# A change to a kernel

A Trainium2 kernel in raw Bass. Each change is traced through the code before it is run; then its result is given, and at the end why.

## The kernel

This version passes the check below. Parts that the changes do not touch are left out, as marked.

~~~python
from contextlib import ExitStack
import numpy as np
import concourse.bass as bass
from concourse import mybir
F32 = mybir.dt.float32
BF16 = mybir.dt.bfloat16
F32R = mybir.dt.float32r
ALU = mybir.AluOpType
ACT = mybir.ActivationFunctionType
AX = mybir.AxisListType
P = 128
D = 256
DC = D // P
T = 1024
KT = T // P
BANK = 512
EPS = 1e-5
FAR = -1e30
def wait(engine, sem, value):
    if not isinstance(value, int) or value > 0:
        engine.wait_ge(sem, value)
def tile_stats(nc, X, STATS, t):
    nc.vector.bn_stats(STATS[:, t, :], X[:, t, :])
def ln_begin(nc, dve, STATS, MEAN, var_ready):
# ... lines 25 to 33 left out
    nc.vector.scalar_tensor_tensor(out=VE, in0=DM, scalar=0.25, in1=VE, op0=ALU.mult, op1=ALU.add).then_inc(var_ready, 1)
# ... lines 35 to 66 left out
class DenseParts:
# ... lines 68 to 83 left out
    def load_piece(self, pool, parts, k):
        i, f, c, h = self.pieces[k]
        wait(pool, self.stored[k % 2], 16 * (k // 2))
# ... lines 87 to 89 left out
    def high_part(self, act, parts, k):
        act.wait_ge(self.raw_in[k % 2], 16 * (k // 2 + 1))
        self.nc.scalar.activation(parts[:, k % 2, 0, :], parts[:, k % 2, 1, :].bitcast(F32), ACT.Copy)\
            .then_inc(self.high_made, 1)
    def low_part(self, pool, parts, k):
        i, f, c, h = self.pieces[k]
        pool.wait_ge(self.high_made, k + 1)
        self.nc.gpsimd.tensor_tensor(parts[:, k % 2, 1, :], parts[:, k % 2, 1, :].bitcast(F32),
                                     parts[:, k % 2, 0, :].bitcast(F32), ALU.subtract).then_inc(self.low_made, 1)
        pool.wait_ge(self.low_made, k + 1)
        pool.dma_start(self.scratch[self.DOWN + 2 * f + i, :, :, c, h * self.COLS:(h + 1) * self.COLS],
                       parts[:, k % 2, :, :].bitcast(F32)).then_inc(self.stored[k % 2], 16)
class EarlyWeights:
    def __init__(self, nc, ctx, Wq, keys, down):
# ... lines 104 to 107 left out
        self.rows = ctx.enter_context(nc.sbuf_tensor("xnT_and_up", [P, DC, T], F32))
# ... lines 109 to 123 left out
def causal_attention(nc, x, X, STATS, MEAN, RS, B, Wq, Wk, Wv, ident, dense, early):
# ... lines 125 to 127 left out
    G = 4
# ... lines 129 to 132 left out
    KW = 62
    KM = KW + 2
# ... lines 135 to 138 left out
    GROUPS = [(g, c, kt) for g in range(2) for c in range(2) for kt in range(4 * (c + 1))]
    NG = len(GROUPS)
    NPT = 4
# ... lines 142 to 180 left out
    for at, u in enumerate(u for u in ORDER if u[0] != "v"):
# ... lines 182 to 190 left out
    with ExitStack() as ctx:
        def sb(name, shape, dt=F32):
            return ctx.enter_context(nc.sbuf_tensor(name, shape, dt))
        def sem(name):
            return ctx.enter_context(nc.semaphore(name))
# ... lines 196 to 203 left out
        PT = sb("probsT", [P, NPT, G, BANK])
# ... lines 205 to 221 left out
        stack_d = nc.dram_tensor("stack_scratch", [2, 2, KR, HH, T], F32).ap()
        max_d = nc.dram_tensor("max_scratch", [2, 2, 2, G * KT, P], F32).ap()
        x_in = sem("x0_in")
        later_in = [sem(f"x{b}_in") for b in range(1, B)]
# ... lines 226 to 263 left out
        def _(sp):
            def store_parts(n, units=range(4)):
# ... lines 266 to 268 left out
                for u in units:
                    side, c = divmod(u, 2)
                    sp.wait_ge(freed[False], NFREE[KF["p", n, u]])
                    rows = stack_d[n % 2, side, :, :, c * BANK:(c + 1) * BANK].rearrange("(d s) h t -> s d h t", s=3)
                    for s, part in enumerate((PARTS_Q, PARTS_K)[side]):
                        sp.dma_start(rows[s], PC[:, (4 * n + u) % 3, part, :].bitcast(F32)).then_inc(parts_stored[(4 * n + u) % 3], 16)
            def load_stacks(n, g):
# ... lines 276 to 281 left out
                for side, stack in enumerate((QS, KS)):
                    rows = stack_d[hf, side].rearrange("r (i e) t -> e r i t", e=2)
                    for e in range(2):
                        sp.dma_start(stack[64 * e:64 * e + KR, hf, 2 * g:2 * g + 2, :].bitcast(F32),
                                     rows[e, :, 2 * g:2 * g + 2]).then_inc(stacks_in[hf][g], 16)
# ... lines 287 to 290 left out
            def load_maxima(n, g):
                hf = n % 2
                sp.wait_ge(maxp_stored, 16 * (2 * n + g + 1))
                rows = max_d[hf, g].rearrange("s (i e t) q -> e s i (t q)", i=2, e=2)
# ... lines 295 to 373 left out
        def bank(k):
            return R[:, BANKS[FRONT[k]][0], :]
        @block.tensor
        def _(pe):
# ... lines 378 to 411 left out
            def score_rows(k, n, g, pr, i, e):
                hf, q = n % 2, 2 * g + pr
                rows = slice(64 * e, 64 * e + KW)
# ... lines 415 to 420 left out
                half = slice(64 * e, 64 * (e + 1))
# ... lines 422 to 433 left out
            def turn_maxima(k, n, g):
                pe.wait_ge(rowmax_ready, 2 * n + g + 1)
                bank_free(k)
                nc.tensor.transpose(bank(k)[0:G * KT, 0:P], NM[:, g, :], ident[:, :]).then_inc(front_done, 1)
# ... lines 438 to 443 left out
            front = {"x": turn_x, "w": values, "p": project, "m": score_rows, "t": turn_maxima, "o": turn_out}
            def scores(i, pr):
# ... lines 446 to 451 left out
                for e in range(2):
                    rows = slice(64 * e, 64 * e + KM)
# ... lines 454 to 457 left out
            def weigh(i):
                n, (g, c, kt) = i // NG, GROUPS[i % NG]
                if i in MASKED:
                    pe.wait_ge(masked, MASKED.index(i) + 1)
                else:
                    pe.wait_ge(probs_ready, 2 * i + 2)
                if kt == 0:
                    wait(pe, out_ready, phase(i))
# ... lines 466 to 479 left out
        def _(act):
            def copy_out(ph):
# ... lines 482 to 484 left out
                nc.scalar.activation(OS[:, ph % 2, :], PV[:, :], ACT.Copy).then_inc(out_ready, 1)
            def turn_x(k, n, t):
                act.wait_ge(front_done, k + 1)
                nc.scalar.activation(XT[:, :, t * P:(t + 1) * P], bank(k)[:, 0:D].rearrange("p (c t) -> p c t", c=DC),
                                     ACT.Copy).then_inc(freed[True], 1)
# ... lines 490 to 498 left out
            def project(k, n, u):
                at, uses = (4 * n + u) % 3, (4 * n + u) // 3
                wait(act, parts_stored[at], 16 * 3 * uses)
                act.wait_ge(front_done, k + 1)
                nc.scalar.activation(PC[:, at, 0, :], bank(k)[:, :], ACT.Copy).then_inc(rounded, 1)
            def exponential(i, pr):
# ... lines 505 to 507 left out
                if pr == 0:
                    wait(act, pv_done, i - NPT + 1)
# ... lines 510 to 524 left out
            for turned, raw in ((wq, WS[0]), (wk, WS[1])):
                for c in range(DC):
                    nc.scalar.activation(turned[:, c], raw[:, c], ACT.Copy).then_inc(weights_turned, 1)
            front = {"x": turn_x, "w": values, "p": project}
# ... lines 529 to 537 left out
        def _(dve):
# ... lines 539 to 577 left out
            def norm(b, t):
                at = KT * b + t
                nc.vector.tensor_scalar(XN[:, t % 2, :], X[:, at, :], MEAN[:, at:at + 1], RS[:, at:at + 1],
                                        ALU.subtract, ALU.mult).then_inc(xn_ready, 1)
# ... lines 582 to 588 left out
            def project(k, n, u):
                dve.wait_ge(rounded, SPLITS.index(("p", n, u)) + 1)
# ... lines 591 to 606 left out
            def turn_maxima(k, n, g):
                wait(dve, maxp_stored, 16 * (2 * n + g))
                dve.wait_ge(front_done, k + 1)
                turned = bank(k)[0:G * KT, 0:P]
                nc.vector.tensor_scalar(MP[:, 0, :], turned, -1.0, None, ALU.mult)
                dve.drain()
                nc.vector.scalar_tensor_tensor(out=MP[:, 1, :], in0=turned, scalar=-1.0, in1=MP[:, 0, :].bitcast(F32),
                                               op0=ALU.mult, op1=ALU.subtract).then_inc(freed[False], 1)
                dve.drain()
                dve.sem_inc(maxp_ready, 1)
            def add_out(k, ph):
# ... lines 618 to 623 left out
                nc.vector.tensor_tensor(ON[:, ph % 2], o[:, :, :, 0:HS], RZ[:, :, :].unsqueeze(3).to_broadcast([P, 4, G, HS]),
                                        ALU.mult).then_inc(freed[False], 1)
# ... lines 626 to 628 left out
                nc.vector.tensor_tensor(X[:, tiles, cols], X[:, tiles, cols],
                                        ON[:, ph % 2].rearrange("p t j d -> p t (j d)"), ALU.add).then_inc(outs_added, 1)
# ... lines 631 to 634 left out
            front = {"x": turn_x, "p": project, "m": row_max, "t": turn_maxima, "o": add_out}
# ... lines 636 to 653 left out
def expert_weights(nc, STATS, MEAN, RS, early, MT, DP, WQT, KB, ident, small_loads, up_load, dense):
    WQ, KY, DN = early.WQ, early.KY, early.rows_of
    NK, _, H, KD = KY.shape
# ... lines 657 to 662 left out
    with ExitStack() as ctx:
# ... lines 664 to 671 left out
        with nc.Block() as block:
# ... lines 673 to 681 left out
            def _(pe):
                def bank(n):
# ... lines 684 to 717 left out
            def _(dve):
# ... lines 719 to 733 left out
                for b in range(NB):
                    dve.wait_ge(high, b + 1)
                    ps = PS[(NC + b) % 4]
                    nc.vector.tensor_tensor(DP[:, b, 1, :, :], ps[:, 0:D].rearrange("p (c e) -> p c e", c=DC),
                                            DP[:, b, 0, :, :].bitcast(F32), ALU.subtract).then_inc(copied_dve, 1)
# ... lines 739 to 744 left out
            def _(act):
# ... lines 746 to 763 left out
                for c in range(DC):
                    act.wait_ge(filled, NC + NB + c + 1)
                    nc.scalar.activation(MT[:, 0, c, :], PS[(NC + NB + c) % 4][:, :], ACT.Copy).then_inc(high, 1)
def expert_ffn(nc, X, STATS, MEAN, RS, B, Wg, bg, Wu, bu, Wd, bd, up, ident, dense_w, early):
# ... lines 768 to 778 left out
    with ExitStack() as ctx:
        def sb(name, shape, dt=F32):
            return ctx.enter_context(nc.sbuf_tensor(name, shape, dt))
        def sem(name):
            return ctx.enter_context(nc.semaphore(name))
# ... lines 784 to 822 left out
        E = [ctx.enter_context(nc.psum_tensor(f"pair_exp{i}", [P, NE], F32)) for i in range(2)]
# ... lines 824 to 850 left out
        def front(k):
            m, i = divmod(k, 2 * TT)
            return m, i // 2 % 2, 2 * (i // 4) + i % 2
# ... lines 854 to 858 left out
        def ring(m):
            units = []
# ... lines 861 to 887 left out
        def _(pe):
# ... lines 889 to 912 left out
            def ring_unit(m, j):
                units = ring(m)
# ... lines 915 to 918 left out
                kind, n, t, a = units[j]
# ... lines 920 to 925 left out
            def dense_unit(bank, m, n):
                u = UNITS * m + n
                pe.wait_ge(slot_in[u % SLOTS], 16 * (u // SLOTS + 1))
                for c in range(DC):
                    for i, (a, b) in enumerate(PARTS):
                        mm = nc.tensor.matmul(bank[:, :], DW[:, u % SLOTS, a, c, :], XT[:, m % 2, b, c, :],
                                              start=(c + i == 0), stop=(c == DC - 1 and i == 2))
                return mm
            def dense(m):
                pe.wait_ge(x_split, TT * (m + 1))
                for e in range(NB):
# ... lines 937 to 940 left out
                    elif e < 4:
                        wait(pe, out_free, TT * (m - 1) + e + 1)
# ... lines 943 to 976 left out
            for k in range(4 * TT):
                m, kind, t = front(k)
                if k >= 2:
                    was = front(k - 2)
# ... lines 981 to 987 left out
        def _(pool):
            def pair_sums(m):
                for t in range(TT):
                    pool.wait_ge(sims_copied, TT * m + t + 1)
                    for h in range(H):
# ... lines 993 to 995 left out
                        wait(pool, masked, k - H + 1)
                        nc.gpsimd.tensor_tensor(A[:, h, :].rearrange("p (i j) -> p i j", i=NR),
                                                SM[:, m % 2, t, 0, h, 0:NR].unsqueeze(2).to_broadcast([P, NR, NK]),
                                                SM[:, m % 2, t, 1, h, :].unsqueeze(1).to_broadcast([P, NR, NK]),
                                                ALU.add).then_inc(a_ready, 1)
            def add_bias(m):
                pool.wait_ge(xn_ready, TT * (m + 1))
                xs = X[:, TT * m:TT * (m + 1), :]
                nc.gpsimd.tensor_tensor(xs, xs, bdr[:, :].unsqueeze(1).to_broadcast([P, TT, D]), ALU.add).then_inc(biased, 1)
# ... lines 1005 to 1011 left out
        def _(act):
            def copy_front(bank, m, kind, t):
                act.wait_ge(front_done, front_at(m, kind, t))
                if kind == 0:
                    nc.scalar.activation(XT[:, m % 2, 0, :, t * P:(t + 1) * P],
                                         bank[:, 0:D].rearrange("p (c t) -> p c t", c=DC), ACT.Copy)\
                      .then_inc(x_high, 1)
                else:
# ... lines 1020 to 1022 left out
                    nc.scalar.activation(SM[:, m % 2, t, :, :, :], bank[:, :], ACT.Copy).then_inc(sims_copied, 1)
            def silu(m, n):
# ... lines 1025 to 1027 left out
                else:
                    f = n - NB
                    wait(act, h_done, FB * m + f - 1)
# ... lines 1031 to 1035 left out
            def exp_pairs(m, t, h):
                T = TT * m + t
                act.wait_ge(a_ready, H * T + h + 1)
                if h < 2:
                    wait(act, summed, 3 * (T - 1) + h + 2)
# ... lines 1041 to 1046 left out
                if h == 1:
                    act.wait_ge(masked, H * T + 1)
                    act.wait_ge(rz_ready, m + 1)
                    wait(act, st_done, 2 * (TT * (m - 1) + t + 1))
                    nc.scalar.activation(S[:, t, :], E[0][:, :], ACT.Copy, scale=RZ[:, H * t:H * t + 1])\
# ... lines 1052 to 1055 left out
            def copies(m, kind, t):
                for j, (k, n, tile, _) in enumerate(ring(m)):
                    if k == kind and j // 4 == t:
                        copy_front(R[j % 2], n, "xs".index(kind), tile)
            for k in range(4 * TT):
                copy_front(R[k % 2], *front(k))
            act.wait_ge(weights_in, ALL_IN)
            exp_top(0)
            for k in range(TT * H):
                exp_pairs(0, k // H, k % H)
                for n in SILUS_AFTER.get(k, ()):
# ... lines 1067 to 1079 left out
        def _(dve):
            def norm(m, t):
                if t == 3:
                    dve.wait_ge(front_done, front_at(m, 0, 0))
                elif m:
                    dve.wait_ge(front_done, front_at(m - 1, 0, t or 3))
                at = TT * m + t
                nc.vector.tensor_scalar(XN[:, t % 3, :], X[:, at, :], MEAN[:, at:at + 1], RS[:, at:at + 1],
                                        ALU.subtract, ALU.mult).then_inc(xn_ready, 1)
            def split(bank, m, t):
                dve.wait_ge(x_high, TT * m + t + 1)
                x = XT[:, m % 2, :, :, t * P:(t + 1) * P]
                nc.vector.tensor_tensor(x[:, 1], bank[:, 0:D].rearrange("p (c t) -> p c t", c=DC), x[:, 0].bitcast(F32),
                                        ALU.subtract).then_inc(x_split, 1)
            def top_sims(m, t):
                wait(dve, masked, H * TT * m)
# ... lines 1096 to 1099 left out
            def candidates(m):
                dve.drain()
                shape = [P, TT * H, TOPK, TOPK]
                nc.vector.tensor_tensor(C[:, :, :, :], TOP[:, 0, :, :].unsqueeze(3).to_broadcast(shape),
                                        TOP[:, 1, :, :].unsqueeze(2).to_broadcast(shape), ALU.add)
# ... lines 1105 to 1108 left out
            def less_max(m):
                dve.drain()
                nc.vector.tensor_scalar(NMX[:, :], T8[:, :, 0], -1.0, None, ALU.mult)
                nc.vector.tensor_tensor(TD[:, :, :], T8[:, :, :], T8[:, :, 0:1].to_broadcast([P, TT * H, TOPK]), ALU.subtract)
                dve.drain()
                dve.sem_inc(td_ready, 1)
            def hidden(m, f):
                dve.wait_ge(u_done, FB * m + f + 1)
                dve.wait_ge(dg_free, ND * m + NB + f + 1)
                nc.vector.scalar_tensor_tensor(out=HT[:, f, :], in0=R[2 + f % 2][:, :], scalar=buc[:, f:f + 1],
                                               in1=GS[:, f % 2, :], op0=ALU.add, op1=ALU.mult).then_inc(h_done, 1)
            def top_sum(m):
                dve.wait_ge(e8_ready, m + 1)
                nc.vector.tensor_reduce(RZ[:, :], TD[:, :, :], AX.X, ALU.add)
# ... lines 1123 to 1125 left out
            def mask(m, t, h):
                T = TT * m + t
                dve.wait_ge(e_ready, H * T + h + 1)
                nc.vector.scalar_tensor_tensor(out=E[h % 2][:, :], in0=A[:, h, :],
                                               scalar=T8[:, H * t + h, TOPK - 1:TOPK], in1=E[h % 2][:, :],
                                               op0=ALU.is_ge, op1=ALU.mult).then_inc(masked, 1)
            def sum_up(m, t, h):
                T = TT * m + t
# ... lines 1134 to 1138 left out
                nc.vector.scalar_tensor_tensor(out=S[:, t, :], in0=E[h % 2][:, :], scalar=RZ[:, H * t + h:H * t + h + 1],
                                               in1=S[:, t, :], op0=ALU.mult, op1=ALU.add,
# ... lines 1141 to 1145 left out
            def rest_to_last(m):
                dve.drain()
                nc.vector.tensor_scalar(SUM[:, :], SUM[:, :], -1.0, float(H), ALU.mult, ALU.add)
                dve.drain()
                nc.vector.tensor_tensor(S[:, :, NE - 1], S[:, :, NE - 1], SUM[:, :], ALU.add).then_inc(s_ready, 1)
            def weigh(m, t, a):
# ... lines 1152 to 1154 left out
                j = [u[1:] for u in ring(m)].index((m, t, a))
                nc.vector.tensor_tensor(part, R[j % 2][:, :].rearrange("p (e t) -> p e t", e=4), part, ALU.mult)\
                  .then_inc(w_ready, 1)
            def add(m, t):
# ... lines 1159 to 1161 left out
                nc.vector.tensor_tensor(X[:, TT * m + t, :], X[:, TT * m + t, :], R[2 + t % 2][:, 0:D], ALU.add)\
# ... lines 1163 to 1167 left out
            def first_half(m):
# ... lines 1169 to 1171 left out
                for f in range(FB):
# ... lines 1173 to 1181 left out
                    if m + 2 < NM and f >= FB - 3:
                        norm(m + 2, f - (FB - 3))
            def second_half(m):
# ... lines 1185 to 1187 left out
                for t in range(TT):
# ... lines 1189 to 1191 left out
                    if t:
                        add(m, t - 1)
                    if t == 1 and m + 2 < NM:
                        norm(m + 2, 3)
                    for h in range(H) if more else ():
# ... lines 1197 to 1200 left out
                        if h == H - 2 and t == TT - 1:
                            add(m, t)
                if more:
                    rest_to_last(m + 1)
                else:
                    add(m, TT - 1)
                    stats(m)
            for t in range(3):
                norm(0, t)
            for t in range(TT):
                split(R[t % 2], 0, t)
                if t == 0:
                    norm(0, 3)
            for t in range(3):
                norm(1, t)
            for t in range(2):
                top_sims(0, t)
            norm(1, 3)
# ... lines 1219 to 1227 left out
            for t in range(3):
                norm(2, t)
            dve.wait_ge(weights_in, ALL_IN)
            top_sum(0)
            for k in range(TT * H):
                choose_head(0, k // H, k % H)
                for f in HIDDEN_AFTER.get(k, ()):
# ... lines 1235 to 1243 left out
            less_max(1)
            second_half(0)
            for m in range(1, NM):
                first_half(m)
                second_half(m)
def rotation_tables(T, hd):
    inv_freq = (1.0 / np.float32(10000.0) ** (np.arange(0, hd, 2, dtype=np.float32) / np.float32(hd))).astype(np.float32)
    ang = np.maximum(np.arange(T, dtype=np.float32) - 1, 0)[None, :] * inv_freq[:, None]
    cos, sin = np.cos(ang), np.sin(ang)
    root = float(hd) ** -0.25
    return ((root * np.concatenate([cos, cos])).astype(np.float32), (root * np.concatenate([-sin, sin])).astype(np.float32))
def rotary_attention(nc, X, STATS, MEAN, RS, B, Wq, Wk, Wv, Wo, cos_d, sin_d, ident, later):
    HD = Wq.shape[0]
    half = HD // 2
    NT = B * KT
    GROUPS = [(4 * g, 4) for g in range(NT // 4 - 1)] + [(NT - 4, 2), (NT - 2, 1), (NT - 1, 1)]
# ... lines 1260 to 1281 stand in the diff
    STEPS = NT + 3
    RING = [(kind, 0, i) for kind, i in FRONT_FIRST]
    for n in range(STEPS):
        RING = RING + y_units(n) + front_units(n) + turn_units(n)
    PLACE = {unit: j for j, unit in enumerate(RING)}
    with ExitStack() as ctx:
        def sb(name, shape, dt=F32):
            return ctx.enter_context(nc.sbuf_tensor(name, shape, dt))
        def sem(name):
            return ctx.enter_context(nc.semaphore(name))
        RAW = sb("w_raw", [P, 4, D])
        WT = sb("w_turned", [P, 3, DC, HD])
        WOT = sb("woT", [HD, D])
        COS = sb("cos_sb", [HD, T])
        SIN = sb("sin_sb", [HD, T])
        XN = sb("xn1", [P, 2, 2, D])
        XT = sb("xnT1", [P, DC, T])
        QK = sb("turned_qk", [HD, 2, 2, 2, T], F32R)
        RC = sb("rot_cos_part", [HD, 2, BANK])
        SW = sb("swapped_part", [HD, 2, BANK])
        V = sb("values1", [P, 2, KT, HD])
        PQ = sb("probs", [P, 2, T])
        PT = sb("probsT1", [P, 2, KT, 4 * P])
        OT = sb("outT1", [HD, 2, 4 * P])
# ... lines 1306 to 1309 left out
        R = [ctx.enter_context(nc.psum_tensor(f"ring1_{i}", [P, BANK], F32)) for i in range(3)]
        SC = [ctx.enter_context(nc.psum_tensor(f"scores1_{i}", [P, T], F32)) for i in range(2)]
        OP = ctx.enter_context(nc.psum_tensor("pv1", [P, BANK], F32))
        w_in = [sem(f"weight1_{n}_in") for n in "qkvo"]
        rot_in = sem("rotation_in")
# ... lines 1315 to 1320 left out
        rc_ready = sem("rc1_ready")
        sw_ready = sem("sw1_ready")
        sin_ready = sem("sin1_ready")
        rope_summed = sem("rope1_summed")
        rope_high = sem("rope1_high")
        rope_ready = sem("rope1_ready")
# ... lines 1327 to 1335 left out
        y_done = sem("y1_done")
        recip_ready = sem("recip1_ready")
        x_added = sem("x1_added")
        def loads(sp):
            for i, w in enumerate((Wq, Wk, Wv)):
                sp.dma_start(RAW[0:HD, i, :], w).then_inc(w_in[i], 16)
            sp.dma_start(RAW[:, 3, :].rearrange("p (a h) -> p a h", a=2), Wo.rearrange("(a p) h -> p a h", p=P))\
              .then_inc(w_in[3], 16)
            sp.dma_start(COS[:, :], cos_d).then_inc(rot_in, 16)
            sp.dma_start(SIN[:, :], sin_d).then_inc(rot_in, 16)
        ln_scales(nc, STATS, MEAN, RS, "a1", loads)
        block = ctx.enter_context(nc.Block())
        def bank_of(unit):
            return R[PLACE[unit] % 3]
        def x_count(b, i):
            return 4 * b + i + 1
        def r_count(kind, b, i):
# ... lines 1353 to 1358 stand in the diff
        @block.sync
        def _(sp):
            sp.wait_ge(w_ready, 4)
            later.load(sp, W1R)
            later.load_half(sp, W1R, 1)
        @block.tensor
        def _(pe):
            def freed(unit):
                if PLACE[unit] < 3:
                    pe.wait_ge(w_ready, 4)
                    return
                kind, b, i = RING[PLACE[unit] - 3]
                if kind == "x":
                    pe.wait_ge(xt_ready, x_count(b, i))
                elif kind in SIDES:
                    pe.wait_ge(sw_ready, 2 * r_count(kind, b, i))
# ... lines 1375 to 1380 left out
            def turn_x(unit):
# ... lines 1382 to 1384 left out
                for k in range(2):
                    for c in range(DC):
                        mm = nc.tensor.transpose(bank_of(unit)[:, (DC * k + c) * P:(DC * k + c + 1) * P],
                                                 XN[:, i % 2, k, c * P:(c + 1) * P], ident[:, :])
                mm.then_inc(x_done, 1)
            def project(unit):
# ... lines 1391 to 1393 left out
                for c in range(DC):
                    mm = nc.tensor.matmul(bank_of(unit)[:, :], WT[:, SIDES.index(kind), c, :],
                                          XT[:, c, i * BANK:(i + 1) * BANK], start=(c == 0), stop=(c == DC - 1))
                mm.then_inc(r_done, 1)
            def values(unit):
# ... lines 1399 to 1401 left out
                for t in range(4):
                    for c in range(DC):
                        mm = nc.tensor.matmul(bank_of(unit)[:, t * P:(t + 1) * P],
# ... lines 1405 to 1407 left out
            def front(unit):
                if unit[0] == "x":
                    turn_x(unit)
                elif unit[0] == "v":
                    values(unit)
                else:
                    project(unit)
            def scores(n):
                b, t = divmod(n, KT)
                pe.wait_ge(rope_ready, r_count("q", b, t // 4))
                wait(pe, exp_done, n - 1)
                for q in range(2):
                    pe.wait_ge(rope_ready, r_count("k", b, q))
                    for j, (of_q, of_k) in enumerate(PARTS):
                        mm = nc.tensor.matmul(SC[n % 2][:, q * BANK:(q + 1) * BANK],
                                              QK[:, of_q, 0, b % 2, t * P:(t + 1) * P],
                                              QK[:, of_k, 1, b % 2, q * BANK:(q + 1) * BANK], start=(j == 0), stop=(j == 2))
                mm.then_inc(scores_done, 1)
            def turn_probs(unit):
# ... lines 1427 to 1429 left out
                for k in range(4):
                    mm = nc.tensor.transpose(bank_of(unit)[:, k * P:(k + 1) * P],
                                             PQ[:, n % 2, (4 * i + k) * P:(4 * i + k + 1) * P], ident[:, :])
                mm.then_inc(t_done, 1)
            def weighted_values(g):
                start, size = GROUPS[g]
                b = start // KT
                pe.wait_ge(pt_ready, 2 * (start + size))
                pe.wait_ge(v_ready, v_count(b, 1))
                wait(pe, ot_ready, g)
                for k in range(KT):
                    mm = nc.tensor.matmul(OP[:, 0:size * P], V[:, b % 2, k, :], PT[:, g % 2, k, 0:size * P],
                                          start=(k == 0), stop=(k == KT - 1))
                mm.then_inc(pv_done, 1)
            def out_projection(unit):
                _, start, size = unit
# ... lines 1446 to 1448 left out
                for i in range(size):
                    at = start + i - GROUPS[g][0]
                    mm = nc.tensor.matmul(bank_of(unit)[:, i * D:(i + 1) * D], OT[:, g % 2, at * P:(at + 1) * P],
                                          WOT[:, :], start=True, stop=True)
                mm.then_inc(y_done, 1)
            for i in range(4):
                pe.wait_ge(w_in[i], 16)
                wait(pe, w_ready, i - 1)
# ... lines 1457 to 1459 left out
            for kind, i in FRONT_FIRST:
                front((kind, 0, i))
            for n in range(STEPS):
                if n < NT:
                    scores(n)
                for unit in y_units(n):
                    out_projection(unit)
                for unit in front_units(n):
                    front(unit)
                if n in PV_AT:
                    weighted_values(PV_AT[n])
                for unit in turn_units(n):
                    turn_probs(unit)
        @block.gpsimd
        def _(pool):
            def rotate(kind, b, i):
                n = r_count(kind, b, i)
                tok = slice(i * BANK, (i + 1) * BANK)
                pool.wait_ge(sw_ready, 2 * n)
                nc.gpsimd.tensor_tensor(SW[:, n % 2, :], SW[:, n % 2, :], SIN[:, tok], ALU.mult).then_inc(sin_ready, 1)
                pool.wait_ge(sin_ready, n)
                pool.wait_ge(rc_ready, n)
                nc.gpsimd.tensor_tensor(RC[:, n % 2, :], RC[:, n % 2, :], SW[:, n % 2, :], ALU.add).then_inc(rope_summed, 1)
            def low_part(kind, b, i):
                n = r_count(kind, b, i)
                tok = slice(i * BANK, (i + 1) * BANK)
                pool.wait_ge(rope_high, n)
                nc.gpsimd.tensor_tensor(QK[:, 1, SIDES.index(kind), b % 2, tok], RC[:, n % 2, :],
                                        QK[:, 0, SIDES.index(kind), b % 2, tok].bitcast(F32), ALU.subtract)\
# ... lines 1489 to 1499 stand in the diff
                    rotate(*unit)
                for unit in turned:
                    low_part(*unit)
        @block.scalar
        def _(act):
            def swap(kind, b, i):
# ... lines 1506 to 1518 stand in the diff
                wait(act, t_done, 2 * (n - 1))
                nc.scalar.activation(PQ[:, n % 2, :], SC[n % 2][:, :], ACT.Exp, bias=NMX[:, n % 2:n % 2 + 1],
                                     accum_out=ZS[:, n % KT:n % KT + 1]).then_inc(exp_done, 1)
            def keep_turned(unit):
                _, n, i = unit
                g = GROUP_OF[n]
                at = n - GROUPS[g][0]
                act.wait_ge(t_done, 2 * n + i + 1)
                wait(act, pv_done, g - 1)
                nc.scalar.activation(PT[:, g % 2, 4 * i:4 * i + 4, at * P:(at + 1) * P],
                                     bank_of(unit)[:, :].rearrange("p (k q) -> p k q", k=4), ACT.Copy)\
                  .then_inc(pt_ready, 1)
            def keep_product(g):
                size = GROUPS[g][1]
# ... lines 1533 to 1554 stand in the diff
                dve.wait_ge(w_done, i + 1)
                src = R[i % 2][:, 0:D]
                if i < 2:
                    nc.vector.tensor_copy(WT[:, i, :, 0:half], src.rearrange("p (c h two) -> p c h two", c=DC, two=2)[:, :, :, 0])
                    nc.vector.tensor_copy(WT[:, i, :, half:HD], src.rearrange("p (c h two) -> p c h two", c=DC, two=2)[:, :, :, 1])\
                      .then_inc(w_ready, 1)
                else:
                    dst = WT[:, 2, :, :] if i == 2 else WOT[:, :].rearrange("p (c h) -> p c h", c=DC)
                    nc.vector.tensor_copy(dst, src.rearrange("p (c h) -> p c h", c=DC)).then_inc(w_ready, 1)
            def norm(b, i):
                wait(dve, x_done, x_count(b, i) - 2)
                for k in range(2):
                    at = KT * b + 2 * i + k
                    op = nc.vector.tensor_scalar(XN[:, i % 2, k, :], X[:, at, :], MEAN[:, at:at + 1], RS[:, at:at + 1],
# ... lines 1569 to 1578 stand in the diff
                                      bank_of(("x", b, i))[:, :].rearrange("p (k c t) -> p k c t", k=2, c=DC))\
                  .then_inc(xt_ready, 1)
# ... lines 1581 to 1589 stand in the diff
                                      bank_of(("v", b, i))[:, :].rearrange("p (t h) -> p t h", t=4)).then_inc(v_ready, 1)
            def front(unit):
                if unit[0] == "x":
                    keep_x(*unit[1:])
                elif unit[0] == "v":
                    keep_values(*unit[1:])
                else:
                    cosine(*unit)
            def row_max(n):
                dve.wait_ge(scores_done, n + 1)
                nc.vector.tensor_reduce(NMX[:, n % 2:n % 2 + 1], SC[n % 2][:, :], AX.X, ALU.max, negate=True)\
                  .then_inc(max_ready, 1)
            def add(unit):
                _, start, size = unit
                z = slice(start % KT, start % KT + size)
                dve.wait_ge(exp_done, start + size)
                nc.vector.reciprocal(RZ[:, z], ZS[:, z]).then_inc(recip_ready, 1)
                dve.wait_ge(y_done, y_count(start))
                dve.wait_ge(recip_ready, y_count(start))
                for i in range(size):
                    n = start + i
                    nc.vector.scalar_tensor_tensor(out=X[:, n, :], in0=bank_of(unit)[:, i * D:(i + 1) * D],
                                                   scalar=RZ[:, n % KT:n % KT + 1], in1=X[:, n, :],
                                                   op0=ALU.mult, op1=ALU.add).then_inc(x_added, 1)
            def stats(unit):
                _, start, size = unit
                for n in range(start, start + size):
                    dve.wait_ge(x_added, n + 1)
                    tile_stats(nc, X, STATS, n)
            for i in range(2):
# ... lines 1620 to 1631 stand in the diff
                    row_max(n)
                for unit in y_units(n):
                    add(unit)
                for unit in front_units(n):
                    front(unit)
                for unit in y_units(n):
                    stats(unit)
                if n < NT:
                    norms_ahead(n)
                if n in SPLIT_AT:
                    later.split(dve, W1R, SPLIT_AT.index(n))
class MixtureWeights:
    def __init__(self, nc, ctx, Wm, bm, emb, W1, b1, W2, b2, Wo, bo):
        def sb(name, shape, dt=F32):
            return ctx.enter_context(nc.sbuf_tensor(name, shape, dt))
        self.nc = nc
        self.HD, self.E = emb.shape
        self.I = W1.shape[2]
        self.G = P // self.HD
# ... lines 1651 to 1654 left out
        self.w2 = sb("w2_sb", [self.I, self.E, self.HD])
# ... lines 1656 to 1667 left out
    def load(self, sp, raw):
# ... lines 1669 to 1675 left out
        for j in range(self.G):
            row = slice(self.HD * j, self.HD * (j + 1))
# ... lines 1678 to 1683 left out
    def load_half(self, sp, raw, k):
        wait(sp, self.half_split, k)
        experts = slice(k * self.E // 2, (k + 1) * self.E // 2)
        for j in range(self.G):
            sp.dma_start(raw[self.HD * j:self.HD * (j + 1), :, :], self.arrays[3][experts].rearrange("e d i -> d e i"),
                         allow_slow_non_contiguous=True).then_inc(self.half_in[k], 16)
    def split(self, dve, raw, k):
        low = slice(2 * self.HD, 4 * self.HD)
# ... lines 1692 to 1697 left out
        self.nc.vector.tensor_tensor(part[low], raw[low, :, :], part[low].bitcast(F32), ALU.subtract)\
            .then_inc(self.half_split, 1)
def mixture_ffn(nc, X, STATS, MEAN, RS, B, weights, out, ident):
    HD, E, I, G = weights.HD, weights.E, weights.I, weights.G
    HC = D // P
# ... lines 1703 to 1705 left out
    NM = B * KT // TT
# ... lines 1707 to 1714 left out
    with ExitStack() as ctx:
        def sb(name, shape, dt=F32):
            return ctx.enter_context(nc.sbuf_tensor(name, shape, dt))
        def sem(name):
            return ctx.enter_context(nc.semaphore(name))
# ... lines 1720 to 1740 left out
        gate_d = nc.dram_tensor("gate_scratch", [2, P, TM], F32).ap()
# ... lines 1742 to 1763 left out
        FRONT_AT = {1: [("x", 0)], 3: [("x", 1)], 5: [("x", 2)], 7: [("x", 3)], 9: [("h", 0), ("s", 0)],
# ... lines 1765 to 1773 left out
        def fronts(b, on_pe):
            ahead = []
            for k in pairs(b):
                m, at = divmod(k // 2, NU)
                if k % 2 == 0:
                    ahead += [(part, m + {"o": -1, "n": 2}.get(part, 1), t) for part, t in FRONT_AT.get(at, ())]
            return [u for u in ahead if 0 <= u[1] < NM and (u[0] in ON_PE) == on_pe]
        def outs(b):
            i, odd = divmod(b, 2)
# ... lines 1783 to 1788 left out
        def bank(*use):
# ... lines 1790 to 1792 left out
        def _(sp):
# ... lines 1794 to 1797 left out
            def load_slices(m, par, c, s):
                sp.wait_ge(slices_stored[c], 16 * (m + 1))
                sp.dma_start(HS[HD * s:HD * (s + 1), par, G * c:G * (c + 1), :].bitcast(F32),
                             slice_d[par, s % 2, c * P:(c + 1) * P].rearrange("(h d) t -> d h t", d=HD))\
# ... lines 1802 to 1806 left out
            def spread(m, par, q):
                hc, e = divmod(GE * q, E)
                if m or q >= GGROUPS:
                    sp.wait_ge(bank_free, USE["e", NU * m + GE * (q - GGROUPS + 1) - 1, 0] + 1)
                rows = gate_d[par].rearrange("(c j e) t -> c j e t", c=HC, e=E)
                for j in range(G):
                    sp.dma_start(GS[HD * j:HD * (j + 1), q % GGROUPS, :, :],
                                 rows[hc, j, e:e + GE].unsqueeze(0).to_broadcast([HD, GE, TM]))\
                      .then_inc(gate_in[q % GGROUPS], 16)
            def one_block(m, par, first, last):
                for q in range(NG):
                    spread(m, par, q)
                    if not last:
                        for c in STORE_AT.get(q, ()):
                            store_slices(m + 1, 1 - par, c)
                        for c in LOAD_AT.get(q, ()):
# ... lines 1823 to 1839 left out
        def _(pe):
            def take(*use):
                if USE[use] >= 2:
                    pe.wait_ge(bank_free, USE[use] - 1)
                return bank(*use)
# ... lines 1845 to 1880 left out
            def hidden(k):
                n, p = divmod(k, 2)
                m, (hc, e) = n // NU, divmod(n % NU, E)
# ... lines 1884 to 1891 left out
            def expert_out(n):
                pe.wait_ge(gelu_done, 2 * n + 2)
                ob = take("e", n, 0)
                for j in range(G):
                    mm = nc.tensor.matmul(ob[HD * j:HD * (j + 1), :], w2[:, n % E, :],
                                          GH[:, (2 * n + j // 2) % GHB, j % 2, :], start=True, stop=True,
                                          tile_position=(0, HD * j))
                mm.then_inc(bank_done, 1)
            front = {"x": turn_x, "h": project, "l": logits, "g": turn_gates, "o": output}
            for part, t in FRONT:
                if part in ON_PE:
                    front[part](0, t)
            for b in range(BURSTS + 1):
# ... lines 1905 to 1908 left out
                for part, m, t in fronts(b, True):
                    front[part](m, t)
# ... lines 1911 to 1913 left out
        def _(pool):
            pool.sem_inc(y_added, 1)
            def let_front_pass(n):
                i, r = divmod(n, 3)
# ... lines 1918 to 1927 left out
            def sum_up(m, par):
                pool.wait_ge(xn_ready, TT * (m + 1))
                xs = X[:, TT * m:TT * (m + 1), :]
                nc.gpsimd.tensor_tensor(xs, xs, bor[:, :].unsqueeze(1).to_broadcast([P, TT, D]), ALU.add)\
                  .then_inc(biased, 1)
                for u in range(NU):
                    hc, e = divmod(u, E)
# ... lines 1935 to 1939 left out
                    else:
                        let_front_pass(n)
                        nc.gpsimd.tensor_tensor(CM[:, par, hc, :], CM[:, par, hc, :], Y[:, u % 2, :], ALU.add)\
# ... lines 1943 to 1946 left out
        def _(act):
# ... lines 1948 to 1961 left out
            for k in range(PAIRS):
                gelu(*divmod(k, 2))
                m, at = divmod(k // 2, NU)
# ... lines 1965 to 1969 left out
        def _(dve):
            def norm(m, half):
                for t in range(2 * half, 2 * half + 2):
                    nc.vector.tensor_scalar(XN[:, t, :], X[:, TT * m + t, :], MEAN[:, TT * m + t:TT * m + t + 1],
                                            RS[:, TT * m + t:TT * m + t + 1], ALU.subtract, ALU.mult).then_inc(xn_ready, 1)
# ... lines 1975 to 1981 left out
            def project(m, h):
                ob = done("h", m, h)
                wait(dve, slices_stored[h], 16 * m)
# ... lines 1985 to 2014 left out
            def weigh(m, _):
                dve.drain()
                rz = RZ[:, :, :].rearrange("p t h -> p (t h)").unsqueeze(2)
                nc.vector.tensor_tensor(EXP[:, :, :].rearrange("p t (h e) -> p (t h) e", e=E), flat(EX),
                                        rz.to_broadcast([P, TT * H, E]), ALU.mult).then_inc(gates_ready, 1)
            def turn_gates(m, _):
                ob = done("g", m, 0)
                wait(dve, gates_stored, 16 * m)
# ... lines 2023 to 2029 left out
            def gate_unit(n):
# ... lines 2031 to 2036 left out
                if e:
                    wait(dve, y_added, n)
                nc.vector.scalar_tensor_tensor(out=Y[:, u % 2, :] if e else CM[:, m % 2, hc, :], in0=ob[:, :],
                                               scalar=b2c[:, e:e + 1], in1=GS[:, q % GGROUPS, i, :], op0=ALU.add,
                                               op1=ALU.mult).then_inc(bank_free, 1)
            front = {"n": norm, "x": turn_x, "h": project, "s": split, "l": logits, "m": maxima, "d": less_max,
# ... lines 2043 to 2068 left out
def program(nc, a, out):
    B = a["L0_attn_x"].shape[0]
    NT = B * KT
# ... lines 2072 to 2116 left out
~~~

## The check

Each version is built for the chip and then run in the instruction-level simulator with its race detector on. The run must end, and the outputs must be finite and agree with the reference within bounds. A version can fail by a data race, a semaphore race, a deadlock, NaN or inf, wrong values, a read of memory that it has not written, or a refusal by the build. The simulator fills memory that was never written with NaN and refuses most reads of bytes that still belong to an earlier tile.

## Change 1, to the kernel above

~~~diff
--- before.py
+++ after.py
@@ -1260,22 +1260,27 @@
     GROUP_OF = [g for g, (_, size) in enumerate(GROUPS) for _ in range(size)]
     PV_AT = {start + size + 1: g for g, (start, size) in enumerate(GROUPS)}
     FRONT_FIRST = [("x", 0), ("x", 1), ("x", 2), ("x", 3), ("k", 0), ("q", 0), ("k", 1), ("q", 1)]
-    SPLIT_AT = 20, 30
-    FRONT_AT = {0: [("x", 0), ("x", 1)], 2: [("k", 0), ("q", 0)], 3: [("v", 0)],
-                4: [("x", 2), ("x", 3)], 5: [("k", 1), ("q", 1)], 7: [("v", 1)]}
+    SPLIT_AT = 20, 44
+    FIRST_AT = {0: [("v", 0, 0), ("x", 1, 0), ("x", 1, 1)], 1: [("v", 0, 1), ("x", 1, 2), ("x", 1, 3)],
+                2: [("k", 1, 0), ("q", 1, 0)], 3: [("v", 1, 0)], 4: [("k", 1, 1), ("q", 1, 1)],
+                5: [("x", 2, 0), ("x", 2, 1)], 6: [("v", 1, 1)]}
+    FRONT_AT = {0: [("k", 1, 0), ("q", 1, 0)], 1: [("x", 1, 2), ("x", 1, 3)], 2: [("v", 1, 0)],
+                4: [("k", 1, 1), ("q", 1, 1)], 5: [("x", 2, 0), ("x", 2, 1)], 6: [("v", 1, 1)]}
     SIDES = "qk"
     R_ORDER = [("k", 0), ("q", 0), ("k", 1), ("q", 1)]
     def front_units(n):
         b, t = divmod(n, KT)
-        units = [("v", 0, t)] if n < 2 else []
-        if b + 1 < B:
-            units = units + [(kind, b + 1, i) for kind, i in FRONT_AT.get(t, [])]
+        at = FIRST_AT if b == 0 else FRONT_AT
+        return [(kind, b + ahead, i) for kind, ahead, i in at.get(t, []) if b + ahead < B]
+    def y_units(n):
+        units = []
+        if n - 2 in PV_AT:
+            start, size = GROUPS[PV_AT[n - 2]]
+            units += [("y", start + 2, 2)] if size == 4 else []
+        if n - 1 in PV_AT:
+            start, size = GROUPS[PV_AT[n - 1]]
+            units += [("y", start, min(2, size))]
         return units
-    def y_units(n):
-        if n - 1 not in PV_AT:
-            return []
-        start, size = GROUPS[PV_AT[n - 1]]
-        return [("y", start + i, min(2, size - i)) for i in range(0, size, 2)]
     def turn_units(n):
         return [("t", n - 1, i) for i in range(2)] if 1 <= n <= NT else []
     PARTS = ((0, 0), (0, 1), (1, 0))
@@ -1353,6 +1358,10 @@
             return 4 * b + R_ORDER.index((kind, i)) + 1
         def v_count(b, i):
             return 2 * b + i + 1
+        def cos_part(n):
+            return PT[0:HD, 1, n - 3, :] if n in (3, 4) else RC[:, n % 2, :]
+        def sin_part(n, rows):
+            return PT[rows, 1, n - 1, :] if n in (3, 4) else SW[rows, n % 2, :]
         def y_count(start):
             return sum((size + 1) // 2 for s, size in GROUPS if s + size <= start) + \
                 (start - GROUPS[GROUP_OF[start]][0]) // 2 + 1
@@ -1489,11 +1498,6 @@
                   .then_inc(rope_ready, 1)
             later.clear()
             pool.wait_ge(rot_in, 32)
-            for i in range(2):
-                for kind, at in R_ORDER[2 * i:2 * i + 2]:
-                    rotate(kind, 0, at)
-                for kind, at in R_ORDER[2 * i:2 * i + 2]:
-                    low_part(kind, 0, at)
             for n in range(NT):
                 turned = [unit for unit in front_units(n) if unit[0] in SIDES]
                 for unit in turned:
@@ -1506,13 +1510,14 @@
                 n = r_count(kind, b, i)
                 bank = bank_of((kind, b, i))
                 act.wait_ge(rc_ready, n)
-                wait(act, rope_ready, n - 2)
-                nc.scalar.activation(SW[0:half, n % 2, :], bank[half:HD, :], ACT.Copy).then_inc(sw_ready, 1)
-                nc.scalar.activation(SW[half:HD, n % 2, :], bank[0:half, :], ACT.Copy).then_inc(sw_ready, 1)
+                if n > 4:
+                    act.wait_ge(rope_ready, n - 2)
+                nc.scalar.activation(sin_part(n, slice(0, half)), bank[half:HD, :], ACT.Copy).then_inc(sw_ready, 1)
+                nc.scalar.activation(sin_part(n, slice(half, HD)), bank[0:half, :], ACT.Copy).then_inc(sw_ready, 1)
             def high_part(kind, b, i):
                 n = r_count(kind, b, i)
                 act.wait_ge(rope_summed, n)
-                nc.scalar.activation(QK[:, 0, SIDES.index(kind), b % 2, i * BANK:(i + 1) * BANK], RC[:, n % 2, :], ACT.Copy)\
+                nc.scalar.activation(QK[:, 0, SIDES.index(kind), b % 2, i * BANK:(i + 1) * BANK], cos_part(n), ACT.Copy)\
                    .then_inc(rope_high, 1)
             def exps(n):
                 act.wait_ge(max_ready, n + 1)
@@ -1533,22 +1538,29 @@
                 act.wait_ge(pv_done, g + 1)
                 wait(act, y_done, y_count(GROUPS[g - 2][0] + GROUPS[g - 2][1] - 1) if g >= 2 else 0)
                 nc.scalar.activation(OT[:, g % 2, 0:size * P], OP[:, 0:size * P], ACT.Copy).then_inc(ot_ready, 1)
-            for k, i in R_ORDER:
-                swap(k, 0, i)
-                high_part(k, 0, i)
+            swap("k", 0, 0)
+            swap("q", 0, 0)
+            high_part("k", 0, 0)
+            swap("k", 0, 1)
+            high_part("q", 0, 0)
+            high_part("k", 0, 1)
+            swap("q", 0, 1)
+            high_part("q", 0, 1)
             for n in range(STEPS):
                 for unit in front_units(n):
                     if unit[0] in SIDES:
                         swap(*unit)
                 if n < NT:
                     exps(n)
+                turned = [unit for unit in front_units(n - 1) if unit[0] in SIDES] if n else []
                 if n in PV_AT:
+                    for unit in turned:
+                        high_part(*unit)
                     keep_product(PV_AT[n])
                 for unit in turn_units(n):
                     keep_turned(unit)
-                for unit in front_units(n - 1) if n else ():
-                    if unit[0] in SIDES:
-                        high_part(*unit)
+                for unit in turned if n not in PV_AT else ():
+                    high_part(*unit)
         @block.vector
         def _(dve):
             def turn_weights(i):
@@ -1569,10 +1581,9 @@
                                                  ALU.subtract, ALU.mult)
                 op.then_inc(xn_ready, 1)
             def norms_ahead(n):
-                b, t = divmod(n + 1, KT)
-                if t in (0, 4) and b + 1 < B:
-                    for i in range(t // 2, t // 2 + 2):
-                        norm(b + 1, i)
+                for kind, b, i in front_units(n + 1):
+                    if kind == "x":
+                        norm(b, i)
             def keep_x(b, i):
                 dve.wait_ge(x_done, x_count(b, i))
                 nc.vector.tensor_copy(XT[:, :, 2 * i * P:2 * (i + 1) * P].rearrange("p c (k t) -> p k c t", k=2),
@@ -1581,9 +1592,24 @@
             def cosine(kind, b, i):
                 n = r_count(kind, b, i)
                 dve.wait_ge(r_done, n)
-                wait(dve, rope_ready, n - 2)
-                nc.vector.tensor_tensor(RC[:, n % 2, :], bank_of((kind, b, i))[:, :], COS[:, i * BANK:(i + 1) * BANK],
+                if n > 4:
+                    dve.wait_ge(rope_ready, n - 2)
+                nc.vector.tensor_tensor(cos_part(n), bank_of((kind, b, i))[:, :], COS[:, i * BANK:(i + 1) * BANK],
                                         ALU.mult).then_inc(rc_ready, 1)
+            def rotate_first(kind, i):
+                n = r_count(kind, 0, i)
+                dve.wait_ge(sw_ready, 2 * n)
+                nc.vector.tensor_tensor(sin_part(n, slice(0, HD)), sin_part(n, slice(0, HD)), SIN[:, i * BANK:(i + 1) * BANK],
+                                        ALU.mult).then_inc(sin_ready, 1)
+                dve.wait_ge(sin_ready, n)
+                dve.wait_ge(rc_ready, n)
+                nc.vector.tensor_tensor(cos_part(n), cos_part(n), sin_part(n, slice(0, HD)), ALU.add).then_inc(rope_summed, 1)
+            def low_part_first(kind, i):
+                n = r_count(kind, 0, i)
+                tok = slice(i * BANK, (i + 1) * BANK)
+                dve.wait_ge(rope_high, n)
+                nc.vector.tensor_tensor(QK[:, 1, SIDES.index(kind), 0, tok], cos_part(n),
+                                        QK[:, 0, SIDES.index(kind), 0, tok].bitcast(F32), ALU.subtract).then_inc(rope_ready, 1)
             def keep_values(b, i):
                 dve.wait_ge(v_done, v_count(b, i))
                 nc.vector.tensor_copy(V[:, b % 2, 4 * i:4 * i + 4, :],
@@ -1620,12 +1646,23 @@
                 norm(0, i)
             for i in range(4):
                 turn_weights(i)
-            for kind, i in FRONT_FIRST:
-                if (kind, i) == ("k", 0):
-                    dve.wait_ge(rot_in, 32)
-                front((kind, 0, i))
-                if kind == "x" and i < 2:
+            for i in range(4):
+                front(("x", 0, i))
+                if i < 2:
                     norm(0, i + 2)
+            dve.wait_ge(rot_in, 32)
+            cosine("k", 0, 0)
+            cosine("q", 0, 0)
+            rotate_first("k", 0)
+            cosine("k", 0, 1)
+            rotate_first("q", 0)
+            rotate_first("k", 1)
+            low_part_first("k", 0)
+            low_part_first("q", 0)
+            low_part_first("k", 1)
+            cosine("q", 0, 1)
+            rotate_first("q", 1)
+            low_part_first("q", 1)
             norms_ahead(-1)
             for n in range(STEPS):
                 if n < NT:
~~~

### Trace

1. Hunks in order.
 - Schedule tables: `SPLIT_AT` goes from 20, 30 to 20, 44. `FIRST_AT` is new and `FRONT_AT` changes. `front_units` and `y_units` are rewritten, so `RING` and `PLACE` over the three PSUM banks `R` change.
 - `cos_part`/`sin_part`: units 3 and 4 live in `PT[:, 1, 0..3, :]`, the others in `RC`/`SW`.
 - Pool: the batch-0 rotate and low-part loop is removed.
 - ACT `swap`/`high_part`: new operands, a guard `n > 4`, a new prologue order, and `high_part` ahead of `keep_product` in PV steps.
 - DVE: `norms_ahead`, `cosine`, `rotate_first`, `low_part_first` and the prologue. Semaphores touched are `sin_ready`, `rope_summed`, `rope_ready`, `rc_ready`, `sw_ready`, `rope_high`.

2. Shapes. `values` fills 128 columns per tile and is viewed as `(t h)` with t=4 over 512 columns, so HD=128. `PT` is `[P, 2, KT, 4 * P]` F32, so `PT[0:HD, 1, 0, :]` is [128, 512], like `RC[:, n % 2, :]`. Unit 3 takes cos slot 0 and sin slot 2; unit 4 takes slots 1 and 3. They are disjoint. The DVE inputs are at most one PSUM tensor plus SBUF tensors starting at partition 0, which is legal. Nothing grows.

3. Does the prologue block? The counts are k0=1, q0=2, k1=3, q1=4.
 - PE places: x0..x3 are 0..3, k0=4, q0=5, k1=6, q1=7. k1 needs x3's `xt_ready` 4; q1 needs `sw_ready` 2 from k0.
 - DVE: cosine 1, cosine 2, rotate 1 (`sw_ready` 2), cosine 3, rotate 2 (4), rotate 3 (6), low 1, 2, 3, cosine 4, rotate 4 (8), low 4.
 - ACT: swap 1, swap 2, high 1, swap 3, high 2, high 3, swap 4, high 4.
 - Swap 3 needs `rc_ready` 3, and high 1 before it needs `rope_summed` 1; DVE issues both before waiting for `sw_ready` 6. High 3 needs `rope_summed` 3, given before low 1 waits. Cosine 4 needs `r_done` 4, which depends only on swap 1. The chain runs through, and each semaphore rises in unit order.

4. Are same-engine reads on DVE covered? The skill's VectorE page says DRAIN does not make a same-engine read-after-write safe. `rotate_first` waits `sin_ready` n and `rc_ready` n before its add. `low_part_first` reads that sum only after `rope_high` n, which ACT raises after `rope_summed` n. Covered.

5. Two engines now raise `sin_ready`, `rope_summed` and `rope_ready`: DVE 1..4, Pool from 5. Could Pool's fifth come early? Pool's `rotate` for unit 5 waits `sw_ready` 10. ACT's swap 5 waits `rc_ready` 5. DVE's cosine 5 comes after `low_part_first("q", 1)` on a strict FIFO queue. The values therefore cannot mix: increments 1..4 precede every Pool increment.

6. RC and SW reuse. Unit 5 uses slot 1, last used by unit 1, and the wait is `rope_ready` 3. Unit 6 uses slot 0, last used by unit 2, and the wait is 4. Unit 7 waits for 5. Removing the waits for units 3 and 4 goes with their move into `PT`, where there is no earlier tenant.

7. When does `PT[:, 1]` get its real content? Group 1 starts at tile 4, and `keep_turned` for it waits `t_done` 9. Its `wait(act, pv_done, g - 1)` is zero, so it protects nothing. The transpose of tile 4 needs its exponential, then `scores(4)`, which executes `pe.wait_ge(rope_ready, r_count("q", b, t // 4))`, that is 4. That value is DVE's last read of `cos_part(4)`, behind all earlier uses. Closed transitively.

8. Unit order by step (batches 0, 1, 2).
 - n=0: v00, x10, x11. n=1: v01, x12, x13. n=2: k10, q10. n=3: v10. n=4: k11, q11. n=5: x20, x21. n=6: v11.
 - n=8: k20, q20. n=9: x22, x23. n=10: v20. n=12: k21, q21. n=13: x30, x31. n=14: v21.
 - This matches `x_count`, `r_count` and `v_count`. Past the last batch `b + ahead < B` empties the lists.

9. `XT` has one copy. v00 precedes x10 and v01 precedes x12 on PE; matmuls complete in program order and `keep_x` waits `x_done`. x20 (n=5) overwrites tokens last read by v10 (n=3). x22 (n=9) follows v11 (n=6), and x30 (n=13) follows v20 (n=10).

10. `V` and `QK` parity. V of batch 2 is written from n=10, and batch 0's last PV is at step 9. QK of batch 2 is written after its projection at n=8, which PE issues after `scores(7)`. `scores(16)` needs `rope_ready` 11, and that unit is issued at n=12.

11. `XN`. `norms_ahead(-1)` makes x10 and x11, waiting `x_done` 3 and 4. `norms_ahead(0)` makes x12 and x13, waiting 5 and 6; PE transposes x10 and x11 in step 0, before DVE gets there. `norms_ahead(4)` waits 7 and 8.

12. y units. PV for group 0 is at 5, so y(0,2) is at n=6 and y(2,2) at n=7. The next group's PV is at 9, with y at 10 and 11. At the end, PV NT-3 gives y at NT-2 and NT-1; the short groups give NT, NT+1 and NT+2, the last step of `STEPS`. Every tile appears once and `y_count` rises by one. `keep_product` of the (NT-2,1) group at step NT needs y of the (NT-8,4) group, done at NT-1. `ZS[2:4]`, read at step 7, is rewritten by `exps(10)` and `exps(11)`, behind `row_max(10)` on DVE.

13. Ring by places. v00=8 waits `sw_ready` 4, x10=9 waits 6, x11=10 waits 8. n=1: 11..15; n=2: k10=16 waits x13, q10=17 waits t(0,0), kept by ACT in step 1; t(1,1)=19 waits k10. n=5: x20=27, x21=28 (waits t(3,0), ACT step 4), t(4,1)=30 waits x20. n=6: y=31, v11=32 waits t(4,0), t(5,1)=34 waits y. n=8: k20=38 waits y(2,2), added in DVE step 7. Nothing waits on a later step. The `freed` arms for v, t and y are left out.

14. ACT order. In step 5, `high_part` of units 7 and 8 moves ahead of `keep_product(0)`; it needs only `rope_summed` from Pool. Step 9 is alike. No unit is run twice, because of `if n not in PV_AT`.

15. `SPLIT_AT` 44 is reached only if NT + 3 > 44, so B must be at least 6. B comes from the input shape, which is not printed. With B=4 the second split would never run. The mixture weights' half 1 would then be unsplit or awaited for ever. The printed lines do not settle it. Within reach, the sync engine's `load_half` only waits for the first split at 20, so 44 is merely later.

16. Weighing. No printed access or wait is left uncovered. The riskiest new access is the borrowed `PT[:, 1]`, closed by `scores(4)` waiting `rope_ready` 4. What remains is the unseen batch count against 44 and the hidden `freed` arms. The forecast is a pass.

Verdict before the run: it passes the check (chance of passing: 84 in 100).

### Result

The version passed the check. It also gave the right result on a Trainium2 chip.

## Why change 1 passed

A near version deadlocked:

~~~text
DeadlockException: Deadlock detected!
simulate(): machine quiescent with 26 timeline(s) still parked — deadlock:
  core 0 I-31990: parked on SemWait { wait: SyncWait { sync_type: semaphore, id: 193, ant_name: Some("w1_half_split"), wait_mode: sem_ge_imm, wait_value: Some(1), wait_reg: None }, receive_overhead_ns: 0 }
  core 0 I-32056: parked on SemWait { wait: SyncWait { sync_type: semaphore, id: 211, ant_name: Some("rope1_ready"), wait_mode: sem_ge_imm, wait_value: Some(3), wait_reg: None }, receive_overhead_ns: 29 }
[cut]
~~~

From that version to this one:

~~~diff
--- before.py
+++ after.py
@@ -1544,6 +1544,6 @@
             swap("k", 0, 1)
             high_part("q", 0, 0)
+            high_part("k", 0, 1)
             swap("q", 0, 1)
-            high_part("k", 0, 1)
             high_part("q", 0, 1)
             for n in range(STEPS):
~~~

The easiest place to break was the interleaving of the batch-0 rotary prologue on ACT and DVE. DVE runs `low_part_first("k", 1)` before `cosine("q", 0, 1)`, and the former waits `rope_high` 3. ACT gives that value in `high_part("k", 0, 1)`, which must therefore stand before `swap("q", 0, 1)`, since swap 4 waits `rc_ready` 4, raised only by that later cosine. This version has the order right: high 3 needs only `rope_summed` 3, which `rotate_first("k", 1)` gives before any low part waits.

The near version put swap 4 first. ACT then held at `rc_ready` 4 with high 3 behind it, and DVE held at `rope_high` 3 with cosine 4 behind it: a cycle. `rope_ready` stops at 2. The message's wait on `rope1_ready` for 3 is likely `scores(0)` on PE, asking for `r_count("k", 0, 1)`. The `w1_half_split` wait for 1 is likely `load_half`, whose split comes at step 20. Both would be victims; the printed part shows neither wait of the cycle.

The rule comes from the code, with the skill's strict FIFO queues for ScalarE and VectorE: an instruction cannot supply a value that an earlier one on its queue needs through another engine. The borrowed `PT[:, 1]` is guarded by `scores(4)` waiting `rope_ready` 4.

The trace in hindsight. The forecast was right. Step 3 decided it: it lists both queues in their right order and finds high 3 fed by `rope_summed` 3. It never states the tight link, that cosine 4 stands behind low 3, which needs high 3 ahead of swap 4. Its "which depends only on swap 1" is false: r_done 4 also needs the earlier x copies, `xt_ready` 4 among them, as the same step says of k1. Step 16 names the borrowed `PT` as the riskiest access, while the near run shows that the ACT order was the thin place.

Steps 13 and 15 rested on left-out lines: the `freed` arms for v, t and y, and the batch count against 44. The pass settles both doubts for the checked input; other batch counts are not run.

To carry over. When a prologue is interleaved by hand over two in-order queues, write both orders side by side and check, for each wait, that its supplier does not stand behind an instruction that needs something later on the waiting queue.
